# A change to a kernel

A Trainium2 kernel in Tile for eight cores. Each change is traced through the code before it is run; then its result is given, and at the end why.

## The inputs

From the reference program:

~~~python
kernel_name = 'mk_metaformer_d1_conv_nhwc512_r4_e845f2'
~~~

The reference program's inputs, by name, type and shape, before any split over the cores:

~~~text
x: bfloat16 [4, 32, 32, 128]
L0_conv_qkv_w: bfloat16 [384, 128]
L0_conv_qkv_b: bfloat16 [384]
L0_conv_proj_w: bfloat16 [128, 128]
L0_conv_proj_b: bfloat16 [128]
L0_ffn_gate_w: bfloat16 [8, 128]
L0_ffn_gate_b: bfloat16 [8]
L0_ffn_sw1: bfloat16 [2, 512, 128]
L0_ffn_sb1: bfloat16 [2, 512]
L0_ffn_sw2: bfloat16 [2, 128, 512]
L0_ffn_sb2: bfloat16 [2, 128]
L0_ffn_rw1: bfloat16 [8, 512, 128]
L0_ffn_rb1: bfloat16 [8, 512]
L0_ffn_rw2: bfloat16 [8, 128, 512]
L0_ffn_rb2: bfloat16 [8, 128]
~~~

## The kernel

This version passes the check below.

~~~python
import contextlib
import numpy as np
from concourse import mybir
from concourse.libnrt import PhysicalAddress
from concourse.replica_groups import get_dma_mask_from_physical, logical_to_physical_core_id
F32 = mybir.dt.float32
BF16 = mybir.dt.bfloat16
ALU = mybir.AluOpType
ACT = mybir.ActivationFunctionType
AX = mybir.AxisListType
def input_shard_spec():
    return {"x": (("core_a", "core_b"), "hbm", None, None)}
def _consts():
    ch = np.arange(128)
    c = ch % 8
    n = np.arange(64)
    i, j = n // 8, n % 8
    inv = 1.0 / 10000.0 ** (np.arange(0, 4, 2, dtype=np.float32) / 4.0)
    pos = np.where(c[:, None] < 4, i[None, :], j[None, :]).astype(np.float32)
    ang = pos * inv[(c % 4) // 2][:, None].astype(np.float32)
    cos = np.cos(ang)
    sin = np.sin(ang) * np.where(c % 2 == 0, -1.0, 1.0)[:, None]
    p = np.arange(128)
    hmask = ((ch // 8) % 4)[:, None] == np.arange(4)[None, :]
    gmask = (p // 64)[:, None] == np.arange(2)[None, :]
    iota8 = np.broadcast_to(np.arange(8), (128, 8))
    parts = [cos, sin, hmask, gmask, iota8]
    return np.concatenate([np.asarray(a, np.float32) for a in parts], axis=1)
def kernel(tc, ins, outs):
    nc = tc.nc
    x = ins["x"]
    out = outs[0]
    cst_np = _consts()
    NCST = cst_np.shape[1]
    cst_d = nc.inline_tensor(cst_np, name="cst_tab")
    with contextlib.ExitStack() as es:
        pool = es.enter_context(tc.sbuf_pool(name="sb", bufs=1))
        work = es.enter_context(tc.sbuf_pool(name="wk", bufs=2))
        psM = es.enter_context(tc.psum_pool(name="psM", bufs=1))
        NB = {"s": 2, "z": 2, "v": 1, "w": 1, "m": 2}
        def pm(shape, dt=F32, tag="m"):
            return psM.tile(shape, dt, tag=tag, name="ps_" + tag, bufs=NB[tag])
        xs = pool.tile([128, 2, 2, 128], BF16, name="xs")
        for u in range(2):
            (nc.sync, nc.scalar)[u].dma_start(out=xs[:, u].rearrange("p k c -> p (k c)"),
                                in_=x[0, u::2].rearrange("i (J k) c -> i J (k c)", k=2))
        qkvT = pool.tile([128, 384], BF16, name="qkvT")
        nc.sync.dma_start_transpose(out=qkvT[:].rearrange("p (o r) -> p o r", o=1), in_=ins["L0_conv_qkv_w"][:, :])
        cst = pool.tile([128, NCST], F32, name="cst")
        nc.scalar.dma_start(out=cst[:], in_=cst_d[:, :])
        w1p = pool.tile([128, 10, 512], BF16, name="w1p")
        w1T = pool.tile([128, 10, 512], BF16, name="w1T")
        w2T = pool.tile([128, 4, 10, 128], BF16, name="w2T")
        wpT = pool.tile([128, 128], BF16, name="wpT")
        w1b = pool.tile([127, 10, 512], BF16, name="w1b")
        def load_w1(e0, src):
            e1 = e0 + src.shape[0]
            nc.sync.dma_start_transpose(out=w1T[:, e0:e1].rearrange("p e f -> p (e f)").rearrange("p (o r) -> p o r", o=1),
                                        in_=src.rearrange("e f d -> (e f) d"))
        def spread_w1(e0, e1):
            nc.sync.dma_start(out=w1b[:, e0:e1],
                              in_=w1T[127:128, e0:e1].rearrange("p e f -> p (e f)").unsqueeze(1).broadcast_to([1, 127, 512 * (e1 - e0)]))
        load_w1(0, ins["L0_ffn_sw1"][:, :, :])
        nc.sync.dma_start_transpose(out=wpT[:].rearrange("p (o r) -> p o r", o=1), in_=ins["L0_conv_proj_w"][:, :])
        load_w1(2, ins["L0_ffn_rw1"][0:4, :, :])
        spread_w1(0, 2)
        load_w1(6, ins["L0_ffn_rw1"][4:8, :, :])
        spread_w1(2, 6)
        nc.sync.dma_start_transpose(
            out=w2T[:, :, 0:2].rearrange("p c e d -> p c (e d)"),
            in_=ins["L0_ffn_sw2"][:, :, :].rearrange("e d f -> (e d) f"))
        spread_w1(6, 10)
        for h in range(2):
            nc.sync.dma_start_transpose(
                out=w2T[:, :, 2 + 4 * h:6 + 4 * h].rearrange("p c e d -> p c (e d)"),
                in_=ins["L0_ffn_rw2"][4 * h:4 * h + 4, :, :].rearrange("e d f -> (e d) f"))
        zz = pool.tile([128, 128], BF16, name="zz")
        nc.gpsimd.memset(zz[:], 0.0)
        ident = pool.tile([128, 128], BF16, name="ident")
        nc.gpsimd.memset(ident[:], 0.0)
        mhalf = pool.tile([128, 2], F32, name="mhalf")
        nc.gpsimd.memset(mhalf[:], -0.5)
        bqkv = pool.tile([3, 128], BF16, name="bqkv")
        nc.gpsimd.dma_start(out=bqkv[:], in_=ins["L0_conv_qkv_b"][:].rearrange("(a d) -> a d", a=3))
        nc.gpsimd.affine_select(out=ident[:], in_=ident[:], compare_op=ALU.not_equal, fill=1.0, base=0,
                                pattern=[[-1, 128]], channel_multiplier=1)
        va = pool.tile([128, 4, 16, 2, 9], BF16, name="va")
        nc.vector.memset(va[:], 0.0)
        on = [pool.tile([128, 2, 2, 64], BF16, name=f"on{w}") for w in range(2)]
        for g in range(2):
            nc.vector.memset(va[64 * g:64 * g + 64, :, :, g, 8:9], 1.0)
        ones = pool.tile([128, 128], BF16, name="ones")
        nc.vector.memset(ones[:], 1.0)
        tT = pool.tile([128, 2, 256], BF16, name="tT")
        cwT = pool.tile([128, 2, 2, 128], BF16, name="cwT")
        gw = pool.tile([8, 128], BF16, name="gw")
        gb = pool.tile([8, 1], BF16, name="gb")
        gwp = pool.tile([8, 128], BF16, name="gwp")
        bp = pool.tile([128, 128], BF16, name="bp")
        b2 = pool.tile([128, 128], BF16, name="b2")
        nc.vector.memset(b2[:], 0.0)
        nc.vector.memset(bp[:], 0.0)
        def late_pool_work():
            nc.gpsimd.dma_start(out=bp[0:1], in_=ins["L0_conv_proj_b"][:].rearrange("(a d) -> a d", a=1))
            nc.gpsimd.memset(tT[96:128], 1.0)
            nc.gpsimd.memset(cwT[:], 1.0)
            nc.gpsimd.dma_start(out=w1p[127:128, 0:2], in_=ins["L0_ffn_sb1"][:, :].rearrange("(o e) f -> o e f", o=1))
            nc.gpsimd.dma_start(out=w1p[127:128, 2:10], in_=ins["L0_ffn_rb1"][:, :].rearrange("(o e) f -> o e f", o=1))
            nc.gpsimd.dma_start(out=gw[:], in_=ins["L0_ffn_gate_w"][:, :])
            nc.gpsimd.dma_start(out=gb[:], in_=ins["L0_ffn_gate_b"][:].rearrange("(a d) -> a d", d=1))
            nc.gpsimd.dma_start(out=b2[8:10], in_=ins["L0_ffn_sb2"][:, :])
            nc.gpsimd.dma_start(out=b2[0:8], in_=ins["L0_ffn_rb2"][:, :])
        hmask = cst[:, 128:132]
        iota8 = cst[:, 134:142]
        cs = pool.tile([128, 2, 64], BF16, name="cs")
        qksw = pool.tile([128, 256], BF16, name="qksw")
        def swap_weights():
            a3 = qkvT[:, 0:256].rearrange("p (a t) -> p a t", t=2)
            b3 = qksw[:].rearrange("p (a t) -> p a t", t=2)
            nc.vector.tensor_copy(b3[:, :, 0:1], a3[:, :, 1:2])
            nc.vector.tensor_copy(b3[:, :, 1:2], a3[:, :, 0:1])
        bsw = pool.tile([3, 128], BF16, name="bsw")
        bT = pool.tile([128, 8], F32, name="bT")
        bvb = pool.tile([128, 1], BF16, name="bvb")
        def swap_bias():
            a3 = bqkv[:].rearrange("p (a t) -> p a t", t=2)
            b3 = bsw[:].rearrange("p (a t) -> p a t", t=2)
            nc.vector.tensor_copy(b3[:, :, 0:1], a3[:, :, 1:2])
            nc.vector.tensor_copy(b3[:, :, 1:2], a3[:, :, 0:1])
        def bias_rows():
            pb = pm([128, 64], BF16, tag="v")
            nc.tensor.transpose(pb[:, 0:3], bqkv[:], ident[0:3, 0:3])
            nc.tensor.transpose(pb[:, 4:7], bsw[:], ident[0:3, 0:3])
            nc.vector.tensor_copy(bT[:, 0:7], pb[:, 0:7])
            nc.vector.tensor_copy(bvb[:], pb[:, 2:3])
        last_pow = [None]
        def ln_stats(src, eps):
            st = work.tile([128, 2, 6], F32, name="st")
            mv = work.tile([128, 2, 2], F32, name="mv")
            for t in range(2):
                nc.vector.bn_stats(out=st[:, t], in_=src[:, t])
            for t in range(2):
                nc.vector.bn_aggr(out=mv[:, t], in_=st[:, t])
            rs = work.tile([128, 2], F32, name="rs")
            ve = work.tile([128, 2], F32, name="ve")
            nc.vector.tensor_scalar(out=ve[:], in0=mv[:, :, 1], scalar1=eps, scalar2=None, op0=ALU.add)
            last_pow[0] = nc.gpsimd.tensor_tensor(out=rs[:], in0=ve[:], in1=mhalf[:], op=ALU.pow)
            return mv, rs
        def ln_apply(src, stats, *engs):
            engs = engs or (nc.vector, nc.vector)
            mv, rs = stats
            xn = work.tile([128, 2, 128], BF16, name="xn")
            for t in range(2):
                engs[t].tensor_scalar(out=xn[:, t], in0=src[:, t], scalar1=mv[:, t, 0:1], scalar2=rs[:, t:t + 1],
                                        op0=ALU.subtract, op1=ALU.mult)
            return xn
        xT = pool.tile([128, 4, 128], BF16, name="xT")
        x1 = pool.tile([128, 2, 2, 128], F32, name="x1")
        cw = pool.tile([128, 2, 2, 8], F32, name="cw")
        gwT = pool.tile([128, 8], BF16, name="gwT")
        def warm(n, tag="w"):
            pd = pm([128, 512], tag=tag)
            for _ in range(n):
                nc.tensor.matmul(pd[:], lhsT=zz[:], rhs=zz[:, 0:1].broadcast_to([128, 512]), start=True, stop=True)
        identg = ident[:].rearrange("p (i g j) -> p g i j", g=2, j=8)
        def to_channels(w, xn):
            pt = pm([128, 2, 128], BF16)
            for t in range(2):
                nc.tensor.matmul(pt[:, t].rearrange("c (g i j) -> c g i j", g=2, j=8), lhsT=xn[:, t], rhs=identg, is_transpose=True, start=True, stop=True)
            nc.scalar.copy(xT[:, 2 * w:2 * w + 2].rearrange("c t n -> c (t n)"), pt[:].rearrange("c t n -> c (t n)"))
        def qk_mm(w, qk, tags=None):
            pr = [pm([128, 4, 64], tag=t) for t in tags] if tags else pm([128, 2, 4, 64])
            rhs = xT[:, 2 * w:2 * w + 2].rearrange("c t n -> c (t n)")
            for a, wt in enumerate((qkvT, qksw)):
                nc.tensor.matmul((pr[a][:] if tags else pr[:, a]).rearrange("c t n -> c (t n)"), lhsT=wt[:, 128 * qk:128 * qk + 128], rhs=rhs, start=True, stop=True)
            return pr
        def csb(a):
            return cs[:, a].unsqueeze(1).broadcast_to([128, 4, 64])
        def rot_mixed(qk, pr):
            qb = work.tile([128, 4, 64], BF16, name="qb1")
            nc.scalar.activation(out=qb[:], in_=pr[1][:], func=ACT.Identity, bias=bT[:, 4 + qk:5 + qk])
            tt = work.tile([128, 2, 4, 64], BF16, name="tt")
            nc.vector.scalar_tensor_tensor(out=tt[:, 0], in0=pr[0][:], scalar=bT[:, qk:qk + 1], in1=csb(0), op0=ALU.add, op1=ALU.mult)
            nc.vector.tensor_tensor(out=tt[:, 1], in0=qb[:], in1=csb(1), op=ALU.mult)
            return tt
        def rot_copy(qk, pr):
            qb = work.tile([128, 2, 4, 64], BF16, name="qb")
            for a in range(2):
                nc.scalar.activation(out=qb[:, a], in_=pr[:, a], func=ACT.Identity, bias=bT[:, 4 * a + qk:4 * a + qk + 1])
            return qb
        def rot_mult(qb):
            tt = work.tile([128, 2, 4, 64], BF16, name="tt")
            for a in range(2):
                nc.vector.tensor_tensor(out=tt[:, a], in0=qb[:, a], in1=csb(a), op=ALU.mult)
            return tt
        def rot_add(qk, tt):
            r = work.tile([128, 4, 64], BF16, name=f"rot{qk}")
            nc.vector.tensor_tensor(out=r[:], in0=tt[:, 0], in1=tt[:, 1], op=ALU.add)
            return r
        def k_masks(r, engines):
            km = work.tile([128, 4, 4, 64], BF16, name="km")
            for j, eng in enumerate(engines):
                if eng is nc.scalar:
                    eng.activation(out=km[:, j], in_=r[:], func=ACT.Copy, scale=hmask[:, j:j + 1])
                else:
                    eng.tensor_scalar(out=km[:, j], in0=r[:], scalar1=hmask[:, j:j + 1], scalar2=None, op0=ALU.mult)
            return km
        def v_mm(w, tag):
            pv = pm([128, 2, 128], tag=tag)
            for t in range(2):
                nc.tensor.matmul(pv[:, t], lhsT=xT[:, 2 * w + t], rhs=qkvT[:, 256:384], start=True, stop=True)
            return pv
        def v_copy(w, pv):
            for g in range(2):
                sl = slice(64 * g, 64 * g + 64)
                nc.scalar.copy(va[sl, 2 * w:2 * w + 2, :, g, 0:8], pv[sl].rearrange("p t (h d) -> p t h d", d=8))
        last_exp = [None]
        def scores(r, qr, km, bs=(0, 1)):
            s1 = {b: pm([128, 2, 4, 64], tag="s") for b in bs}
            for T in range(2):
                for g in range(2):
                    for b in bs:
                        rr = slice(64 * b + 32 * r, 64 * b + 32 * r + 32)
                        nc.tensor.matmul(s1[b][64 * g:64 * g + 64, T], lhsT=qr[rr, 2 * T + g], rhs=km[rr, :, 2 * T + g],
                                         start=(T == 0), stop=(T == 1), skip_group_check=True)
            return s1
        def row_max(s1):
            res = {}
            for b in s1:
                nm = work.tile([128, 8], BF16, name="nm", bufs=4)
                nc.vector.tensor_reduce(out=nm[:], in_=s1[b][:].rearrange("p t j m -> p (t j) m"), axis=AX.X, op=ALU.max, negate=True)
                res[b] = nm
            return res
        def scores_t(r, qr, km, bs=(0, 1)):
            s2 = {b: pm([128, 2, 4, 64], tag="z") for b in bs}
            for T in range(2):
                for j in range(4):
                    for g in range(2):
                        for b in bs:
                            rr = slice(64 * b + 32 * r, 64 * b + 32 * r + 32)
                            nc.tensor.matmul(s2[b][64 * g:64 * g + 64, T, j], lhsT=km[rr, j, 2 * T + g], rhs=qr[rr, 2 * T + g],
                                             start=(T == 0 and j == 0), stop=False, skip_group_check=True)
            return s2
        def sub_max(s2b, nm):
            for k in range(8):
                for g in range(2):
                    nc.tensor.matmul(s2b[64 * g:64 * g + 64, k // 4, k % 4], lhsT=nm[:, k:k + 1].broadcast_to([128, 64]),
                                     rhs=ident[:, 64 * g:64 * g + 64], start=False, stop=True, skip_group_check=True)
        def exps(s2b):
            Eb = work.tile([128, 2, 4, 64], BF16, name="E", bufs=4)
            last_exp[0] = nc.scalar.activation(out=Eb[:], in_=s2b[:], func=ACT.Exp, scale=float(8.0 ** -0.5))
            return Eb
        def av(w, r, E, pav):
            for T in range(2):
                for j in range(4):
                    hp = 4 * r + j
                    for b in range(2):
                        nc.tensor.matmul(pav[64 * b:64 * b + 64, T, hp], lhsT=E[b][:, T, j, :],
                                         rhs=va[:, 2 * w + T, 8 * b + hp].rearrange("p g d -> p (g d)"), start=True, stop=True)
        def normalize(w, pav):
            rc = work.tile([128, 16, 2], F32, name="rc")
            pd = pav[:].rearrange("p t h (g d) -> p (t h) g d", d=9)
            nc.vector.reciprocal(out=rc[:], in_=pd[:, :, :, 8])
            for T in range(2):
                hs = slice(8 * T, 8 * T + 8)
                nc.vector.tensor_tensor(out=on[w][:, T].rearrange("p g (h d) -> p h g d", d=8), in0=pd[:, hs, :, 0:8],
                                        in1=rc[:, hs].unsqueeze(3).broadcast_to([128, 8, 2, 8]), op=ALU.mult)
        def pre_proj(w):
            pp = pm([128, 2, 128])
            for k in range(2):
                nc.tensor.matmul(pp[:, k], lhsT=ident[:], rhs=xs[:, w, k], start=(k == 0), stop=False, skip_group_check=True)
            for k in range(2):
                nc.tensor.matmul(pp[:, k], lhsT=bvb[:].broadcast_to([128, 128]), rhs=wpT[:], start=False, stop=False, skip_group_check=True)
            for k in range(2):
                nc.tensor.matmul(pp[:, k], lhsT=ones[:], rhs=bp[:], start=False, stop=False, skip_group_check=True)
            return pp
        def attn_t(w, tag="m"):
            pT = pm([128, 2, 8, 2, 8], tag=tag)
            for T in range(2):
                for g in range(2):
                    for b in range(2):
                        nc.tensor.matmul(pT[64 * b:64 * b + 64, T, :, g], lhsT=on[w][:, T, g],
                                         rhs=ident[:, 64 * b:64 * b + 64].rearrange("p (i j) -> p i j", j=8), start=True, stop=True)
            aT = work.tile([128, 2, 128], BF16, name="aT")
            nc.scalar.copy(aT[:].rearrange("c k p -> c (k p)"), pT[:].rearrange("c k i g j -> c (k i g j)"))
            return aT
        def proj(w, pp, aT):
            for k in range(2):
                nc.tensor.matmul(pp[:, k], lhsT=aT[:, k], rhs=wpT[:], start=False, stop=True, skip_group_check=True)
        def tokens_t(w, tn):
            pt2 = pm([128, 2, 128], BF16, tag="w")
            for k in range(2):
                nc.tensor.transpose(pt2[:, k], tn[:, k], ident[:])
            nc.vector.tensor_copy(tT[0:127, w].rearrange("c (t p) -> c t p", t=2), pt2[0:127])
        def gate_a(w):
            pl = pm([128, 2, 8], tag="w")
            for dc in range(2):
                nc.tensor.matmul(pl[:, dc], lhsT=tT[:, w, 128 * dc:128 * dc + 128], rhs=gwT[:], start=True, stop=True)
            lg = work.tile([128, 2, 8], F32, name="lg")
            nc.vector.tensor_copy(lg[:], pl[:])
            mx = work.tile([128, 2, 8], F32, name="mx")
            ix = work.tile([128, 2, 8], mybir.dt.uint32, name="ix")
            for dc in range(2):
                nc.vector.max(out=mx[:, dc], in_=lg[:, dc])
            lm = work.tile([128, 2, 8], F32, name="lm")
            nc.vector.tensor_tensor(out=lm[:], in0=lg[:], in1=mx[:, :, 0:1].broadcast_to([128, 2, 8]), op=ALU.subtract)
            return lg, mx, ix, lm
        def gate_b(w, st):
            lg, mx, ix, lm = st
            th = work.tile([128, 2, 8], F32, name="th")
            nc.scalar.activation(out=th[:], in_=lm[:], func=ACT.Tanh, scale=0.5)
            for dc in range(2):
                nc.vector.max_index(out=ix[:, dc], in_max=mx[:, dc], in_values=lg[:, dc])
            ixf = work.tile([128, 2, 2], F32, name="ixf")
            nc.vector.tensor_copy(ixf[:], ix[:, :, 0:2])
            sel = work.tile([128, 2, 2, 8], F32, name="sel")
            for k in range(2):
                nc.vector.tensor_tensor(out=sel[:, k], in0=iota8.unsqueeze(1).broadcast_to([128, 2, 8]),
                                        in1=ixf[:, :, k:k + 1].broadcast_to([128, 2, 8]), op=ALU.is_equal)
            nc.vector.tensor_tensor(out=sel[:, 0], in0=sel[:, 0], in1=sel[:, 1], op=ALU.add)
            return th, sel
        def gate_c1(st):
            th, sel = st
            den = work.tile([128, 2, 8], F32, name="den")
            nc.vector.tensor_scalar(out=den[:], in0=th[:], scalar1=-1.0, scalar2=1.0, op0=ALU.mult, op1=ALU.add)
            nc.vector.reciprocal(out=den[:], in_=den[:])
            ex = work.tile([128, 2, 8], F32, name="ex")
            nc.vector.scalar_tensor_tensor(out=ex[:], in0=th[:], scalar=1.0, in1=den[:], op0=ALU.add, op1=ALU.mult)
            sm = work.tile([128, 2], F32, name="sm")
            nc.vector.tensor_reduce(out=sm[:], in_=ex[:], axis=AX.X, op=ALU.add)
            return ex, sm, sel
        def gate_c2(w, st):
            ex, sm, sel = st
            nc.vector.reciprocal(out=sm[:], in_=sm[:])
            nc.vector.tensor_tensor(out=ex[:], in0=ex[:], in1=sel[:, 0], op=ALU.mult)
            nc.vector.tensor_tensor(out=cw[:, w], in0=ex[:], in1=sm[:].unsqueeze(2).broadcast_to([128, 2, 8]), op=ALU.mult)
            cwb = work.tile([128, 2, 8], BF16, name="cwb")
            nc.vector.tensor_copy(cwb[:], cw[:, w])
            return cwb
        def gate_d(w, cwb):
            pc = pm([128, 2, 128], BF16, tag="w")
            for dc in range(2):
                nc.tensor.transpose(pc[0:8, dc], cwb[:, dc], ident[:])
            nc.vector.tensor_copy(cwT[0:8, w], pc[0:8])
        allo = [nc.dram_tensor(f"allo{u}", [64, 4096], BF16) for u in range(2)]
        groups = [list(range(8))]
        acc = [pool.tile([128, 2, 128], F32, name=f"acc{u}") for u in range(2)]
        ob = [pool.tile([128, 2, 128], BF16, name=f"ob{u}") for u in range(2)]
        ysh = [None, None]
        def g1(w, e):
            hs = work.tile([128, 4, 256], BF16, name="hs", bufs=3)
            for c2 in range(2):
                hp = pm([128, 2, 256], tag="sz"[c2])
                for c in range(2):
                    cc = 2 * c2 + c
                    nc.tensor.matmul(hp[:, c], lhsT=w1p[:, e, 128 * cc:128 * cc + 128], rhs=tT[:, w], start=True, stop=True)
                ge = nc.scalar.activation(out=hs[:, 2 * c2:2 * c2 + 2], in_=hp[:], func=ACT.Gelu)
            return hs
        def g2(w, e, hs):
            if e == 0:
                ysh[w] = pm([128, 2, 128], tag="v")
            if e < 2:
                y = [ysh[w][:, t] for t in range(2)]
            elif (w, e) == (1, 9):
                y = [pm([128, 128], tag="mv"[t])[:] for t in range(2)]
            else:
                yt = pm([128, 2, 128])
                y = [yt[:, t] for t in range(2)]
            order_tc = [(t, c) for t in range(2) for c in range(4)]
            if (w, e) == (1, 9):
                order_tc = [(t, 2 * h + c) for h in range(2) for t in range(2) for c in range(2)]
            for t, c in order_tc:
                    nc.tensor.matmul(y[t], lhsT=hs[:, c, 128 * t:128 * t + 128], rhs=w2T[:, c, e],
                                     start=(c == 0 and (e >= 2 or (e == 0 and t == 0))), stop=(c == 3 and e >= 2),
                                     skip_group_check=True)
            for t in range(2):
                if e >= 2:
                    src = x1[:, w, t] if e == 2 else acc[w][:, t]
                    dst = ob[w][:, t] if e == 9 else acc[w][:, t]
                    nc.vector.scalar_tensor_tensor(out=dst, in0=y[t], scalar=cw[:, w, t, e - 2:e - 1], in1=src,
                                                   op0=ALU.mult, op1=ALU.add)
            if e == 6:
                for t in range(2):
                    nc.tensor.matmul(ysh[w][:, t], lhsT=cwT[:, w, t], rhs=b2[:], start=False, stop=True, skip_group_check=True)
                nc.vector.tensor_tensor(out=acc[w][:], in0=ysh[w][:], in1=acc[w][:], op=ALU.add)
        outv = out.rearrange("b h w c -> (b h w c)").rearrange("(m u f) -> u m f", u=2, f=4096)
        def send(cc, w):
            obf = ob[w][:].rearrange("p k c -> p (k c)")
            (nc.sync if w == 0 else nc.scalar).dma_start(out=outv[w, 0:8].rearrange("i (J f) -> i J f", J=16), in_=obf)
            recv = cc.sems[w]
            for arm in tc.SwitchCoreId([mybir.EngineType.Pool, mybir.EngineType.SP], n=128):
                rank = arm.logical % 8
                base = arm.logical - rank
                def phys(r):
                    return logical_to_physical_core_id(base + r, arm.node_id_4)
                dst = PhysicalAddress.from_phys(phys(0), node_id=arm.node_id_4)
                if rank:
                    cc.remote_dma(allo[w][8 * rank:8 * rank + 8, :].rearrange("i (J f) -> i J f", J=16), obf,
                                  remote_sem=recv, pid=dst.pnc, routing_id=dst.rid,
                                  dma_engine_mask=get_dma_mask_from_physical(phys(rank), dst.phys))
                else:
                    total = sum(bin(get_dma_mask_from_physical(phys(r), dst.phys)).count("1") for r in range(1, 8))
                    if w == 0:
                        cc.wait_entry_barrier(synchronizes=[allo[0][:, :], allo[1][:, :]])
                    cc.wait_inc(recv, total, acquire=[allo[w][:, :]])
                    nc.sync.dma_start(out=outv[w, 8:64], in_=allo[w][8:64, :])
        def order(later, earlier):
            tc.add_manual_dep(later.ins, earlier.ins.name,
                              mybir.DependencyInfo(mybir.DependencyClass.NoSync, mybir.DependencyReason.DATA), reason="order")
        def w1fold(e):
            return nc.gpsimd.tensor_tensor(out=w1p[0:127, e], in0=w1T[0:127, e], in1=w1b[:, e], op=ALU.subtract)
        def gate_weights():
            nc.gpsimd.tensor_scalar(out=gwp[:, 0:127], in0=gw[:, 0:127], scalar1=gw[:, 127:128], scalar2=None, op0=ALU.subtract)
            nc.gpsimd.tensor_copy(gwp[:, 127:128], gb[:])
        def gate_weights_t():
            pg = pm([128, 8], BF16, tag="s")
            nc.tensor.transpose(pg[:], gwp[:], ident[0:8, 0:8])
            return pg
        EN = mybir.EngineType
        with tc.manual_schedule(engines={EN.PE, EN.DVE, EN.Activation, EN.Pool}):
            warm(9)
            st0 = ln_stats(xs[:, 0], 1e-6)
            swap_weights()
            swap_bias()
            xn0 = ln_apply(xs[:, 0], st0)
            to_channels(0, xn0)
            st1 = ln_stats(xs[:, 1], 1e-6)
            bias_rows()
            nc.vector.tensor_copy(cs[:], cst[:, 0:128].rearrange("p (a n) -> p a n", a=2))
            warm(2)
            prK = qk_mm(0, 1, "ss")
            prQ = qk_mm(0, 0)
            tK = rot_mixed(1, prK)
            qbQ = rot_copy(0, prQ)
            rK = rot_add(1, tK)
            xn1 = ln_apply(xs[:, 1], st1, nc.gpsimd, nc.vector)
            late_pool_work()
            km0 = k_masks(rK, (nc.vector, nc.vector, nc.scalar, nc.scalar))
            pv = v_mm(0, "v")
            warm(4)
            to_channels(1, xn1)
            warm(1)
            rQ0 = rot_add(0, rot_mult(qbQ))
            v_copy(0, pv)
            s1 = scores(0, rQ0, km0)
            prK = qk_mm(1, 1)
            prQ = qk_mm(1, 0)
            m0 = row_max(s1)
            qbK = rot_copy(1, prK)
            s2 = scores_t(0, rQ0, km0)
            rK = rot_add(1, rot_mult(qbK))
            sub_max(s2[0], m0[0])
            s1 = scores(1, rQ0, km0)
            sub_max(s2[1], m0[1])
            qbQ = rot_copy(0, prQ)
            E0 = [exps(s2[0]), exps(s2[1])]
            rQ1 = rot_add(0, rot_mult(qbQ))
            km1 = k_masks(rK, (nc.vector, nc.gpsimd, nc.scalar, nc.scalar))
            m1 = row_max(s1)
            pv = v_mm(1, "m")
            warm(3)
            for e in range(4):
                w1fold(e)
            gate_weights()
            s2 = scores_t(1, rQ0, km0)
            pav0 = pm([128, 2, 8, 18], tag="v")
            av(0, 0, E0, pav0)
            sub_max(s2[0], m1[0])
            E1 = [exps(s2[0])]
            s1 = scores(0, rQ1, km1, (0,))
            m0 = row_max(s1)
            sub_max(s2[1], m1[1])
            E1.append(exps(s2[1]))
            s1 = scores(0, rQ1, km1, (1,))
            m0.update(row_max(s1))
            pp0 = pre_proj(0)
            av(0, 1, E1, pav0)
            v_copy(1, pv)
            normalize(0, pav0)
            s1 = scores(1, rQ1, km1, (0,))
            m1 = row_max(s1)
            s2 = scores_t(0, rQ1, km1, (0,))
            sub_max(s2[0], m0[0])
            E0 = [exps(s2[0])]
            warm(1)
            aT = attn_t(0)
            s1 = scores(1, rQ1, km1, (1,))
            m1.update(row_max(s1))
            s2.update(scores_t(0, rQ1, km1, (1,)))
            sub_max(s2[1], m0[1])
            E0.append(exps(s2[1]))
            proj(0, pp0, aT)
            s2 = scores_t(1, rQ1, km1, (0,))
            sub_max(s2[0], m1[0])
            E1 = [exps(s2[0])]
            st0 = ln_stats(pp0, 1e-5)
            nc.vector.tensor_copy(x1[:, 0], pp0[:])
            s2.update(scores_t(1, rQ1, km1, (1,)))
            sub_max(s2[1], m1[1])
            E1.append(exps(s2[1]))
            pav1 = pm([128, 2, 8, 18], tag="v")
            av(1, 0, E0, pav1)
            pg = gate_weights_t()
            tiny = pool.tile([1, 1], F32, name="tiny")
            nc.scalar.activation(out=tiny[:], in_=mhalf[0:1, 0:1], func=ACT.Gelu)
            pp1 = pre_proj(1)
            tn0 = ln_apply(x1[:, 0], st0)
            nc.vector.tensor_copy(gwT[:], pg[:])
            tokens_t(0, tn0)
            av(1, 1, E1, pav1)
            normalize(1, pav1)
            late = pool.tile([1, 1], F32, name="late")
            late_op = nc.gpsimd.tensor_copy(late[:], x1[0:1, 0, 0, 0:1])
            for e in range(4, 7):
                w1fold(e)
        tc.hold_ready_signals(groups, behind=late_op.ins)
        jobs = [(w, e) for w in range(2) for e in range(10)]
        with tc.collective(replica_groups=groups, shared_outs=[allo[0][:, :], allo[1][:, :]], sems=2) as cc:
            with tc.manual_schedule(engines={EN.PE, EN.DVE, EN.Activation}):
                prev = None
                for k, (w, e) in enumerate(jobs):
                    cur = (w, e, g1(w, e))
                    if k == 0:
                        ga = gate_a(0)
                    if k == 1:
                        gs = gate_b(0, ga)
                    if k == 2:
                        aT = attn_t(1, "w")
                        gb = gate_c2(0, gate_c1(gs))
                    if k == 3:
                        proj(1, pp1, aT)
                        st1 = ln_stats(pp1, 1e-5)
                        nc.vector.tensor_copy(x1[:, 1], pp1[:])
                        for e2 in range(7, 10):
                            order(w1fold(e2), last_pow[0])
                    if k == 4:
                        gate_d(0, gb)
                    if k == 6:
                        tn1 = ln_apply(x1[:, 1], st1)
                    if k == 7:
                        tokens_t(1, tn1)
                    if k == 8:
                        ga = gate_a(1)
                    if k == 9:
                        gs = gate_b(1, ga)
                    if k == 10:
                        gs = gate_c1(gs)
                    if k == 11:
                        gb = gate_c2(1, gs)
                    if k == 13:
                        gate_d(1, gb)
                    if prev is not None:
                        g2(*prev)
                    if k == 10:
                        send(cc, 0)
                    prev = cur
                g2(*prev)
            send(cc, 1)
~~~

## The check

Each version is built for the chip and then run in the instruction-level simulator with its race detector on. The run must end, and the outputs must be finite and agree with the reference within bounds. A version can fail by a data race, a semaphore race, a deadlock, NaN or inf, wrong values, a read of memory that it has not written, or a refusal by the build. The simulator fills memory that was never written with NaN and refuses most reads of bytes that still belong to an earlier tile. Tile gives a tile its slot at its first write; tiles of one tag take their slots in the order in which the code first writes them, while other ready work may be reordered; a deadlock over slots is found when the kernel is built.

## Change 1, to the kernel above

~~~diff
--- before.py
+++ after.py
@@ -267,8 +267,14 @@
                                         in1=rc[:, hs].unsqueeze(3).broadcast_to([128, 8, 2, 8]), op=ALU.mult)
         def pre_proj(w):
             pp = pm([128, 2, 128])
-            for k in range(2):
-                nc.tensor.matmul(pp[:, k], lhsT=ident[:], rhs=xs[:, w, k], start=(k == 0), stop=False, skip_group_check=True)
+            if w == 0:
+                for k in range(2):
+                    nc.tensor.matmul(pp[:, k], lhsT=ident[:], rhs=xs[:, w, k], start=(k == 0), stop=False, skip_group_check=True)
+            else:
+                for t in range(2):
+                    for k in range(2):
+                        nc.tensor.matmul(pp[64 * k:64 * k + 64, t], lhsT=ident[:, 64 * t:64 * t + 64], rhs=xs[:, w, k],
+                                         start=(t == 0), stop=False, skip_group_check=True)
             for k in range(2):
                 nc.tensor.matmul(pp[:, k], lhsT=bvb[:].broadcast_to([128, 128]), rhs=wpT[:], start=False, stop=False, skip_group_check=True)
             for k in range(2):
@@ -286,7 +292,8 @@
             return aT
         def proj(w, pp, aT):
             for k in range(2):
-                nc.tensor.matmul(pp[:, k], lhsT=aT[:, k], rhs=wpT[:], start=False, stop=True, skip_group_check=True)
+                tok = aT[:, k] if w == 0 else aT[:, :, 64 * k:64 * k + 64]
+                nc.tensor.matmul(pp[:, k], lhsT=tok, rhs=wpT[:], start=False, stop=True, skip_group_check=True)
         def tokens_t(w, tn):
             pt2 = pm([128, 2, 128], BF16, tag="w")
             for k in range(2):
@@ -342,52 +349,66 @@
             for dc in range(2):
                 nc.tensor.transpose(pc[0:8, dc], cwb[:, dc], ident[:])
             nc.vector.tensor_copy(cwT[0:8, w], pc[0:8])
-        allo = [nc.dram_tensor(f"allo{u}", [64, 4096], BF16) for u in range(2)]
+        allo = [nc.dram_tensor(f"allo{n}", [8, 8 if n == 0 else 4, 4096], BF16) for n in range(3)]
         groups = [list(range(8))]
         acc = [pool.tile([128, 2, 128], F32, name=f"acc{u}") for u in range(2)]
         ob = [pool.tile([128, 2, 128], BF16, name=f"ob{u}") for u in range(2)]
         ysh = [None, None]
-        def g1(w, e):
-            hs = work.tile([128, 4, 256], BF16, name="hs", bufs=3)
-            for c2 in range(2):
-                hp = pm([128, 2, 256], tag="sz"[c2])
-                for c in range(2):
-                    cc = 2 * c2 + c
-                    nc.tensor.matmul(hp[:, c], lhsT=w1p[:, e, 128 * cc:128 * cc + 128], rhs=tT[:, w], start=True, stop=True)
-                ge = nc.scalar.activation(out=hs[:, 2 * c2:2 * c2 + 2], in_=hp[:], func=ACT.Gelu)
+        def g1(w, e, ts):
+            if len(ts) == 2:
+                hs = work.tile([128, 4, 256], BF16, name="hs", bufs=3)
+                for c2 in range(2):
+                    hp = pm([128, 2, 256], tag="sz"[c2])
+                    for c in range(2):
+                        cc = 2 * c2 + c
+                        nc.tensor.matmul(hp[:, c], lhsT=w1p[:, e, 128 * cc:128 * cc + 128], rhs=tT[:, w], start=True, stop=True)
+                    nc.scalar.activation(out=hs[:, 2 * c2:2 * c2 + 2], in_=hp[:], func=ACT.Gelu)
+            else:
+                hs = work.tile([128, 4, 128], BF16, name="hsh", bufs=4)
+                hp = pm([128, 4, 128], tag="sz"[e % 2])
+                for c in range(4):
+                    nc.tensor.matmul(hp[:, c], lhsT=w1p[:, e, 128 * c:128 * c + 128], rhs=tT[:, w, 128 * ts[0]:128 * ts[0] + 128], start=True, stop=True)
+                nc.scalar.activation(out=hs[:], in_=hp[:], func=ACT.Gelu)
             return hs
-        def g2(w, e, hs):
+        def g2(w, e, ts, hs):
             if e == 0:
                 ysh[w] = pm([128, 2, 128], tag="v")
             if e < 2:
-                y = [ysh[w][:, t] for t in range(2)]
-            elif (w, e) == (1, 9):
-                y = [pm([128, 128], tag="mv"[t])[:] for t in range(2)]
+                y = {t: ysh[w][:, t] for t in ts}
             else:
-                yt = pm([128, 2, 128])
-                y = [yt[:, t] for t in range(2)]
-            order_tc = [(t, c) for t in range(2) for c in range(4)]
-            if (w, e) == (1, 9):
-                order_tc = [(t, 2 * h + c) for h in range(2) for t in range(2) for c in range(2)]
-            for t, c in order_tc:
-                    nc.tensor.matmul(y[t], lhsT=hs[:, c, 128 * t:128 * t + 128], rhs=w2T[:, c, e],
+                yt = pm([128, len(ts), 128])
+                y = {t: yt[:, n] for n, t in enumerate(ts)}
+            for n, t in enumerate(ts):
+                for c in range(4):
+                    nc.tensor.matmul(y[t], lhsT=hs[:, c, 128 * n:128 * n + 128], rhs=w2T[:, c, e],
                                      start=(c == 0 and (e >= 2 or (e == 0 and t == 0))), stop=(c == 3 and e >= 2),
                                      skip_group_check=True)
-            for t in range(2):
+            for t in ts:
                 if e >= 2:
                     src = x1[:, w, t] if e == 2 else acc[w][:, t]
                     dst = ob[w][:, t] if e == 9 else acc[w][:, t]
                     nc.vector.scalar_tensor_tensor(out=dst, in0=y[t], scalar=cw[:, w, t, e - 2:e - 1], in1=src,
                                                    op0=ALU.mult, op1=ALU.add)
-            if e == 6:
+            if e == 6 - w:
                 for t in range(2):
                     nc.tensor.matmul(ysh[w][:, t], lhsT=cwT[:, w, t], rhs=b2[:], start=False, stop=True, skip_group_check=True)
                 nc.vector.tensor_tensor(out=acc[w][:], in0=ysh[w][:], in1=acc[w][:], op=ALU.add)
         outv = out.rearrange("b h w c -> (b h w c)").rearrange("(m u f) -> u m f", u=2, f=4096)
-        def send(cc, w):
-            obf = ob[w][:].rearrange("p k c -> p (k c)")
-            (nc.sync if w == 0 else nc.scalar).dma_start(out=outv[w, 0:8].rearrange("i (J f) -> i J f", J=16), in_=obf)
-            recv = cc.sems[w]
+        def send(cc, n):
+            if n == 0:
+                obf = ob[0][:].rearrange("p k c -> p (k c)")
+                nc.sync.dma_start(out=outv[0, 0:8].rearrange("i (J f) -> i J f", J=16), in_=obf)
+                buf = allo[0]
+                dstv = outv[0, 8:64].rearrange("(r i) f -> r i f", i=8)
+            else:
+                t = n - 1
+                obf = ob[1][:, t]
+                rows = outv[1, 4 * t:4 * t + 4].rearrange("i (J k c) -> k i J c", k=2, c=128)
+                for k in range(2):
+                    (nc.sync, nc.scalar)[t].dma_start(out=rows[k], in_=ob[1][64 * k:64 * k + 64, t])
+                buf = allo[n]
+                dstv = outv[1].rearrange("(r s i) f -> s r i f", s=2, i=4)[t, 1:8]
+            recv = cc.sems[n]
             for arm in tc.SwitchCoreId([mybir.EngineType.Pool, mybir.EngineType.SP], n=128):
                 rank = arm.logical % 8
                 base = arm.logical - rank
@@ -395,15 +416,17 @@
                     return logical_to_physical_core_id(base + r, arm.node_id_4)
                 dst = PhysicalAddress.from_phys(phys(0), node_id=arm.node_id_4)
                 if rank:
-                    cc.remote_dma(allo[w][8 * rank:8 * rank + 8, :].rearrange("i (J f) -> i J f", J=16), obf,
+                    block = buf[rank]
+                    block = block.rearrange("i (J f) -> (i J) f", J=16) if n == 0 else block.rearrange("i (J k c) -> k (i J) c", k=2, c=128)
+                    cc.remote_dma(block, obf,
                                   remote_sem=recv, pid=dst.pnc, routing_id=dst.rid,
                                   dma_engine_mask=get_dma_mask_from_physical(phys(rank), dst.phys))
                 else:
                     total = sum(bin(get_dma_mask_from_physical(phys(r), dst.phys)).count("1") for r in range(1, 8))
-                    if w == 0:
-                        cc.wait_entry_barrier(synchronizes=[allo[0][:, :], allo[1][:, :]])
-                    cc.wait_inc(recv, total, acquire=[allo[w][:, :]])
-                    nc.sync.dma_start(out=outv[w, 8:64], in_=allo[w][8:64, :])
+                    if n == 0:
+                        cc.wait_entry_barrier(synchronizes=[a[:, :, :] for a in allo])
+                    cc.wait_inc(recv, total, acquire=[buf[:, :, :]])
+                    nc.sync.dma_start(out=dstv, in_=buf[1:8])
         def order(later, earlier):
             tc.add_manual_dep(later.ins, earlier.ins.name,
                               mybir.DependencyInfo(mybir.DependencyClass.NoSync, mybir.DependencyReason.DATA), reason="order")
@@ -514,12 +537,18 @@
             for e in range(4, 7):
                 w1fold(e)
         tc.hold_ready_signals(groups, behind=late_op.ins)
-        jobs = [(w, e) for w in range(2) for e in range(10)]
-        with tc.collective(replica_groups=groups, shared_outs=[allo[0][:, :], allo[1][:, :]], sems=2) as cc:
+        jobs = [(w, e, (0, 1)) for w in range(2) for e in range(10 - 4 * w)]
+        jobs += [(1, e, (t,)) for t in range(2) for e in range(6, 10)]
+        with tc.collective(replica_groups=groups, shared_outs=[a[:, :, :] for a in allo], sems=3) as cc:
             with tc.manual_schedule(engines={EN.PE, EN.DVE, EN.Activation}):
-                prev = None
-                for k, (w, e) in enumerate(jobs):
-                    cur = (w, e, g1(w, e))
+                todo = []
+                def finish_job():
+                    w, e, ts, _ = job = todo.pop(0)
+                    g2(*job)
+                    if e == 9 and ts != (1,):
+                        send(cc, w)
+                for k, (w, e, ts) in enumerate(jobs):
+                    todo.append((w, e, ts, g1(w, e, ts)))
                     if k == 0:
                         ga = gate_a(0)
                     if k == 1:
@@ -549,10 +578,8 @@
                         gb = gate_c2(1, gs)
                     if k == 13:
                         gate_d(1, gb)
-                    if prev is not None:
-                        g2(*prev)
-                    if k == 10:
-                        send(cc, 0)
-                    prev = cur
-                g2(*prev)
-            send(cc, 1)
+                    while sum(len(job[2]) for job in todo[1:]) >= 2:
+                        finish_job()
+                while todo:
+                    finish_job()
+            send(cc, 2)
~~~

### Trace

1. Hunks in order.
   - `pre_proj`: for w=1, four 64-row matmuls into `pp` (tag `m`).
   - `proj`: a new `lhsT` view for w=1.
   - `allo`: three DRAM tensors, [8,8,4096] and twice [8,4,4096].
   - `g1`/`g2`: take `ts`; new tag `hsh` (4 bufs); half jobs use one `s` or `z` bank; the `v` tag is no longer used at (1,9); the shared bias moves to e=5 for w=1.
   - `send`: takes n in 0..2, with new row views, new remote blocks, and sem n.
   - Collective: three shared outs, `sems=3`.
   - Loop: `todo` replaces `prev`, over 24 jobs.

2. `pre_proj(1)` layout. `pp[64*k:64*k+64, t]` receives `ident[:, 64t:64t+64].T @ xs[:, 1, k]`, so partition 64k+m at t holds the token with old partition 64t+m and old index k. Does `proj` agree? `aT` is [c, T, p] with p = 16i+8g+j and T the old k. `aT[:, :, 64k:64k+64]` has columns 64T+m for p = 64k+m, written to `pp[:, k]`. With the name k there standing for t, this is the same map. The biases from `bvb` and `bp` are the same for all tokens, so they need no permutation.

3. Flags in `pre_proj(1)`. Trips (t,k): (0,0) start, rows 0-63; (0,1) start, rows 64-127; (1,0) and (1,1) without start. Does the second start destroy the first block? The Trainium skill's PSUM page says a start clears the bank only over the quadrants written, so (0,1) leaves quadrants 0-1 alone. At t=1, columns 128-255 have clear bits and are overwritten. The later matmuls accumulate on all 256 columns. `pp` is 1 KiB, one bank. `scores` has the same shape of start, once per 64-row half.

4. Operand legality. Is `aT[:, :, 64*k:64*k+64]` a legal stationary operand? It has 128 partitions and free dims [2,64] with steps 128 and 1, giving 128 columns, bf16. Dim 0 alone carries the partitions, and later dims stay inside the 256-element row. The skill describes an operand as a start plus step/count pairs, so the form can be encoded. No earlier stationary operand in this code has two free dims; the builder's handling of one is not printed. This remains a small unknown.

5. Downstream of `pp1`. `ln_stats`, the `x1[:, 1]` copy, `tokens_t` and the gate all index by (partition, t) alone, so tokens remain consistently permuted through `tT[:, 1]`, `cw[:, 1]`, `cwT[:, 1]` and `acc[1]`. Only the stores need to undo it.

6. Stores for n=1,2. `ob[1][:, t]` partition 64k+16i'+J is old row 4t+i', column pair J, half k. The local rows `outv[1, 4t:4t+4]` as `k i J c` give rows[k] = [4,16,128], fed by 64 rows of 128: 8192 elements both ways, same order. The remote block is [2,64,128] with order 64k+16i'+J, matching `obf`. Merging (i J) is regular: 16·256 = 4096. `dstv` uses m = 8r+4s+i, selects s=t and r=1..7, shape [7,4,4096], equal to `buf[1:8]`. For n=0, `(r i)` gives [7,8,4096]. Local rows 0-7 and ranks 1-7 are disjoint, so every output row is stored exactly once.

7. Loop by hand. k=0: `todo` has one entry; sum over `todo[1:]` is 0. k=1: sum 2, job 0 finishes; this holds to k=15, when (1,4) finishes. k=10 finishes (0,9) and calls `send(cc, 0)`, as before. k=16: remaining jobs (1,5),(1,6,t0), sum 1, nothing finishes. k=17: sum 2, (1,5) finishes. k=18 finishes (1,6,t0), 19 (1,7,t0), 20 (1,8,t0), 21 (1,9,t0), which calls `send(cc, 1)`. k=22 and 23 finish (1,6,t1) and (1,7,t1). The drain finishes (1,8,t1) and (1,9,t1); the latter fails `ts != (1,)`, and `send(cc, 2)` follows outside. Three sends, sems 0, 1, 2, each once.

8. Slots. `hsh` is first written at k=16; its fifth tile at k=20 needs the first, whose last reader `g2(1,6,(0,))` was issued at k=18. Four buffers suffice. `hs` has three: the tile of (1,5) is read at k=17 and no newer `hs` tile follows. Half `hp` is 4·128·4 = 2048 bytes, exactly one bank; uses alternate s,z,s,z, each drained by a Gelu that waits on nothing later than its own matmuls. An `m` half tile is freed by its DVE add. Dropping the `v` tile at (1,9) leaves only `ysh[1]` on `v`. No slot cycle appears. `hsh` adds 4 KiB.

9. The half matmuls. In `g1`, `tT[:, w, 128*ts[0]:...]` gives 128 tokens; four starts in one bank clear bits but nothing is accumulated across them. In `g2`, `hs[:, c, 128*n:...]` with n=0 for a half, while `y[t]`, `cw` and `acc` use t. For full jobs t is the outer loop, so t=0 has completed when t=1's start clears its bits.

10. Does the shared bias moved to e=5 read ready data? `gate_d(1, gb)` writes `cwT[0:8, 1]` at k=13, and `g2(1,5)` is at k=17. `acc[1]` was first written at e=2; both halves receive the sum before e=6 reads `acc[1][:, t]`. `cw[:, 1]` comes at k=11, before (1,2) finishes at k=13.

11. Can `send(cc, 1)` race with the second half? The remote DMA reads `ob[1][:, 0]`, last written by (1,9,t0); later DVE writes touch `ob[1][:, 1]`, other bytes. The SP store after `wait_inc` reads only `buf[1:8]`, so the unwritten block 0 is untouched. `wait_entry_barrier` at n=0 names all three tensors, before the later waits on the same arm.

12. Could the increments of sems 1 and 2 fall short of `total`? `total` counts mask bits per sender, and the same mask goes to `cc.remote_dma`. The block's outer dim is now 2, where it was 8. If engines were chosen from that dim alone, fewer might carry data. The skill says SWDGE posts from all 16 engines whatever the shape, but how `remote_dma` splits under a mask is not printed. No printed line makes the count wrong.

13. Weighing. Layout, flags, slots, order and coverage all close. What is left is unseen builder behaviour: the two-dim stationary view and the [2,64,128] remote block. The riskiest new access is the permuted `proj`, closed by `lhsT=ident[:, 64 * t:64 * t + 64]` writing the same (64k+m, t) map, and undone by `k (i J) c`. The change is expected to pass.

Verdict before the run: it passes the check (chance of passing: 77 in 100).

### Result

The version was refused by the build.

~~~text
AssertionError: matmul: the stationary operand (lhsT) lowers to [[256, 128], [128, 2], [1, 64]], which must be a [K, M] pattern with exactly one free dimension (got 3 dims including the partition dim); slice or rearrange lhsT so its free dims merge (the compiler back end: "RHS AP can only have one free dimension")
~~~

## Why change 1 failed

Another version passed the same check. Against the failing version:

~~~diff
--- before.py
+++ after.py
@@ -288,12 +288,14 @@
                         nc.tensor.matmul(pT[64 * b:64 * b + 64, T, :, g], lhsT=on[w][:, T, g],
                                          rhs=ident[:, 64 * b:64 * b + 64].rearrange("p (i j) -> p i j", j=8), start=True, stop=True)
             aT = work.tile([128, 2, 128], BF16, name="aT")
-            nc.scalar.copy(aT[:].rearrange("c k p -> c (k p)"), pT[:].rearrange("c k i g j -> c (k i g j)"))
+            if w == 0:
+                nc.scalar.copy(aT[:].rearrange("c k p -> c (k p)"), pT[:].rearrange("c k i g j -> c (k i g j)"))
+            else:
+                nc.scalar.copy(aT[:].rearrange("c t (k q) -> c k t q", k=2), pT[:].rearrange("c k (t i) g j -> c k t (i g j)", t=2))
             return aT
         def proj(w, pp, aT):
             for k in range(2):
-                tok = aT[:, k] if w == 0 else aT[:, :, 64 * k:64 * k + 64]
-                nc.tensor.matmul(pp[:, k], lhsT=tok, rhs=wpT[:], start=False, stop=True, skip_group_check=True)
+                nc.tensor.matmul(pp[:, k], lhsT=aT[:, k], rhs=wpT[:], start=False, stop=True, skip_group_check=True)
         def tokens_t(w, tn):
             pt2 = pm([128, 2, 128], BF16, tag="w")
             for k in range(2):
~~~

The fault is the stationary operand of the second projection. For w == 1 the failing version sets `tok = aT[:, :, 64 * k:64 * k + 64]`. `aT` is [128, 2, 128], so a partition step is 256 elements; the slice keeps two runs of 64 that lie 128 apart. 64 steps of 1 do not reach 128, so the two free dims cannot merge, and the pattern is `[[256, 128], [128, 2], [1, 64]]`, as the message prints. The deciding rule comes from the message: `lhsT` must be "a [K, M] pattern with exactly one free dimension".

In the passing kernel `aT[:, k]` is one run of 128, and stays so for w == 0.

The repair moves the permutation into the ScalarE copy: `aT[:].rearrange("c t (k q) -> c k t q", k=2)` is the destination, and the source runs k, t, then the 64 values of (i g j). Each `aT[:, t]` then holds column 64k+q contiguously, and `proj` again takes `aT[:, k]`. This cures the fault and keeps the token order that `pre_proj(1)` writes; the other hunks are unchanged from the failing version, and the repaired one passed.

On a chip. The build refuses this version, so no program exists and nothing reaches a chip.

The trace in hindsight. Step 4 went wrong. It found the right operand and its shape, "free dims [2,64] with steps 128 and 1", then said "the form can be encoded" from the skill's general description of an operand. That description covers operands at large.

The printed code offered a warning that step 4 noted and passed over: "No earlier stationary operand in this code has two free dims". `ident[:]`, `nm[:, k:k + 1].broadcast_to([128, 64])`, `hs[:, c, ...]`, `E[b][:, T, j, :]` and `km[rr, j, 2 * T + g]` each have one, while multi-dim patterns such as `identg` and `km[rr, :, 2 * T + g]` stand as `rhs`. Step 13 named the view among its remaining unknowns, yet still forecast a pass.

Step 1 also says `v` is "no longer used at (1,9)", which is right, and step 7's loop count recounts correctly.

When a change slices the `lhsT` of a plain matmul (no DoubleRow `perf_mode`) across a middle dimension, work out its steps: unless the free dims merge into one, the build refuses it, even though the moving operand may have several.
